# A change to a kernel

A Trainium2 kernel in Tile. Each change is traced through the code before it is run; then its result is given, and at the end why.

## The kernel

This version passes the check below. Parts that the changes do not touch are left out, as marked.

~~~python
from contextlib import ExitStack
import numpy as np
import concourse.bass as bass
import concourse.tile as tile
from concourse import mybir
from concourse._compat import with_exitstack
from concourse.masks import make_identity
F32 = mybir.dt.float32
I32 = mybir.dt.int32
AF = mybir.ActivationFunctionType
ALU = mybir.AluOpType
AX = mybir.AxisListType
PSUM = bass.MemoryType.PSUM
P = 128
D = 256
# ... lines 16 to 21 stand in the diff
    NB = a["x"].shape[0]
    NT = 2 * NB
    const = ctx.enter_context(tc.tile_pool(name="const", bufs=1))
    xp = ctx.enter_context(tc.tile_pool(name="xp", bufs=1))
    hp = ctx.enter_context(tc.tile_pool(name="hp", bufs=2))
    sp = ctx.enter_context(tc.tile_pool(name="sp", bufs=2))
    wp = ctx.enter_context(tc.tile_pool(name="wp", bufs=3))
    def weights(name):
        return wp.tile([P, 8192], F32, tag="w", name=name)
    def load_rows(w, at, name):
        c, e = a[name].shape[0] // P, a[name].shape[1]
        dst = w[:, at : at + c * e].rearrange("p (c e) -> p c e", c=c)
        nc.sync.dma_start(out=dst, in_=a[name].rearrange("(c p) e -> p c e", p=P))
        return dst
    def load_attention(which):
        w = weights(f"w_{which}")
        at = {n: load_rows(w, 2048 * i, f"{which}_{n}") for i, n in enumerate(("wv", "wq", "wk", "wo"))}
        return [at[n] for n in ("wq", "wk", "wv", "wo")]
    def load_const(name, shape, src, queue=nc.sync):
        t = const.tile(shape, F32, tag=name, name=name)
        queue.dma_start(out=t, in_=src)
        return t
    xs = []
# ... lines 45 to 56 left out
    dram = ctx.enter_context(tc.tile_pool(name="dram", bufs=1, space=bass.MemoryType.DRAM))
    def ctx_rows(b, pool, bufs=2):
# ... lines 59 to 63 left out
    ident = const.tile([P, P], F32, tag="ident", name="ident")
# ... lines 65 to 67 left out
    nc.gpsimd.affine_select(
        out=cneg, in_=cneg, compare_op=ALU.is_ge, fill=NEG, base=0,
        pattern=[[-1, P]], channel_multiplier=1,
    )
    tri3 = const.tile([P, 3, P], F32, tag="tri3", name="tri3")
    nc.gpsimd.memset(tri3, 1.0)
    for i in (0, 2):
        nc.gpsimd.affine_select(
            out=tri3[:, i, :], in_=tri3[:, i, :], compare_op=ALU.is_ge, fill=0.0, base=0,
            pattern=[[1, P]], channel_multiplier=-1,
# ... lines 78 to 115 left out
        on = "v" if eng is nc.vector else "g"
# ... lines 117 to 146 left out
    def transposed(h, psum, tag, **kw):
        ps = psum.tile([P, 2, S], F32, tag=tag, name="ps_hT", **kw)
        for c in range(2):
            for t in range(2):
                nc.tensor.transpose(
                    ps[:, c, t * P : (t + 1) * P], h[:, t, c * P : (c + 1) * P], ident
                )
        return ps
    def two_k(ps, lhsT, rhs):
        for c in range(2):
            nc.tensor.matmul(ps, lhsT=lhsT(c), rhs=rhs(c), start=(c == 0), stop=(c == 1))
    def out_proj(b, psum, zT, wo, n):
        po = psum.tile([P, 2, D], F32, tag="mm", name="po")
        for t in range(2):
            for c in range(n):
                nc.tensor.matmul(
                    po[:, t, :], lhsT=zT(c)[:, t * P : (t + 1) * P], rhs=wo(c),
                    start=(c == 0), stop=(c == n - 1),
                )
        nc.vector.tensor_tensor(xs[b], xs[b], po, ALU.add)
    def staggered(steps):
        live = []
        steps = iter(steps)
        while True:
# ... lines 171 to 182 stand in the diff
                rows = slice(64 * j, 64 * j + 64)
                nc.tensor.matmul(
                    sc[:, j, at : at + ks], lhsT=qk[rows, 0, qs], rhs=qk[rows, 1, 0:ks],
                    start=True, stop=True,
                )
        blocks = sc[:, :, 0:384].rearrange("p j (a k) -> p j a k", a=3)
        nc.vector.tensor_tensor(
# ... lines 190 to 197 stand in the diff
            for j in range(2):
                nc.scalar.activation(
                    pr[:, j, sl], sc[:, j, sl], AF.Exp, bias=nmx[:, qt, j : j + 1],
# ... lines 201 to 206 stand in the diff
                ALU.mult,
            )
        return pr
    def pair_T(psum, tag, bufs, pT, blocks, copy):
        tr = psum.tile([P, 512], F32, tag=tag, name="tr", bufs=bufs)
        for src, at in blocks:
            nc.tensor.transpose(tr[:, at : at + P], src, ident)
        copy(pT, tr[:, 0 : P * len(blocks)])
    def causal_pair_av(av, v, pT):
        for j in range(2):
            nc.tensor.matmul(
                av[64 * j : 64 * j + 64, :], lhsT=v(0, j), rhs=pT[:, j, 0:S],
                start=True, stop=False,
            )
        for j in range(2):
            nc.tensor.matmul(
                av[64 * j : 64 * j + 64, P:S], lhsT=v(1, j), rhs=pT[:, j, S:384],
# ... lines 224 to 227 left out
    def context4(b, pool, mm, wk, wv, kt, vt, cpool=None):
        ct = ctx_rows(b, cpool or pool, 3 if cpool else 2)
        yield
        ps = mm([P, 2, S], "ps_k4")
# ... lines 232 to 237 left out
        ps = mm([P, 2, D], "ps_v4")
# ... lines 239 to 244 left out
    def fill(gens, n, ahead=1):
        for _ in range(n):
            while gens and next(gens[0], 0) == 0:
                gens.pop(0)
                if len(gens) > ahead:
                    next(gens[ahead])
    rt_stack = ctx.enter_context(ExitStack())
    rt = rt_stack.enter_context(tc.tile_pool(name="rt", bufs=1, side="right"))
    NSLOT = 8 * NB * S
    gates = rt.tile([P, NT, 2], F32, tag="gates", name="gates")
    hots = rt.tile([P, NT, 2, 8], F32, tag="hots", name="hots")
    slots = rt.tile([P, NT, 2], F32, tag="slots", name="slots")
    rows = rt.tile([P, NT, 2], I32, tag="rows", name="rows")
    count = rt.tile([P, 8], F32, tag="count", name="count")
    first = rt.tile([P, 8], F32, tag="first", name="first")
    num = rt.tile([P, NT], F32, tag="num", name="num")
    ones = rt.tile([P, P], F32, tag="ones", name="ones")
    nc.gpsimd.memset(count, 0.0)
    for e in range(8):
        nc.gpsimd.memset(first[:, e : e + 1], float(e * NB * S - 1))
    nc.gpsimd.iota(rows, pattern=[[P, NT], [0, 2]], base=0, channel_multiplier=1)
    nc.vector.tensor_copy(num, rows[:, :, 0])
# ... lines 267 to 272 stand in the diff
        pool = st.enter_context(tc.tile_pool(name="s01", bufs=2))
        psum = st.enter_context(tc.tile_pool(name="p01", bufs=2, space=PSUM))
        nw = pool.tile([P, D], F32, tag="nw", name="nw", bufs=1)
        nc.sync.dma_start(out=nw, in_=a["m_nw"].partition_broadcast(P))
        gw = pool.tile([P, 2, 8], F32, tag="gw", name="gw", bufs=1)
        nc.sync.dma_start(out=gw, in_=a["m_gw"].rearrange("(c p) e -> p c e", p=P))
        b2 = pool.tile([8, D], F32, tag="b2", name="b2", bufs=1)
        nc.sync.dma_start(out=b2, in_=a["m_b2"])
        bo0 = pool.tile([P, D], F32, tag="bo0", name="bo0", bufs=1)
        nc.sync.dma_start(out=bo0, in_=a["a0_bo"].partition_broadcast(P))
        zero = pool.tile([P, NSLOT // P], F32, tag="zT", name="zero", bufs=8)
        nc.gpsimd.memset(zero, 0.0)
# ... lines 285 to 287 left out
        def mm_tile(shape, name):
            return psum.tile(shape, F32, tag="mm", name=name, bufs=4)
# ... lines 290 to 305 left out
            hTs[l, b] = hp.tile([P, 2, S], F32, tag="hT", name="hT")
# ... lines 307 to 316 left out
        def project(l, b, hp, i):
# ... lines 318 to 320 left out
                    mm_tile([P, 2, S], "ps_qk"),
                    pool.tile([P, 2, S], F32, tag="qk", name="qk", bufs=2),
                )
            ps, qk = qks[l, b, hp]
# ... lines 325 to 337 left out
        def scores(l, b, hp):
            _, qk = qks.pop((l, b, hp))
# ... lines 340 to 343 left out
            sc = psum.tile([P, 2, 2, S], F32, tag="sc", name="sc", bufs=2)
            for t in range(2):
                for j in range(2):
                    part = slice(64 * j, 64 * j + 64)
# ... lines 348 to 351 left out
            nmx = pool.tile([P, 2, 2], F32, tag="nmx", name="nmx", bufs=4)
            sm = pool.tile([P, 2, 2], F32, tag="sm", name="sm", bufs=4)
            pr = prs[l, b, hp] = pool.tile([P, 2, 2, S], F32, tag="pr", name="pr", bufs=4)
# ... lines 355 to 374 left out
                    pTs[l, b, hp] = pool.tile([P, 2, 384], F32, tag="pT", name="pT", bufs=2)
# ... lines 376 to 379 left out
                    pTs[l, b, hp] = pool.tile([P, 2, 2, S], F32, tag="pT", name="pT", bufs=2)
# ... lines 381 to 385 left out
            pair_T(psum, "mm", 4, pT, blocks, nc.scalar.copy if l and j else nc.vector.tensor_copy)
# ... lines 387 to 389 left out
            av = mm_tile([P, S], "av")
# ... lines 391 to 401 left out
            zT = zTs[l, b, hp] = pool.tile([P, S], F32, tag="zT", name="zT", bufs=8)
# ... lines 403 to 407 left out
            po = mm_tile([P, D], "po")
# ... lines 409 to 418 left out
        def route(b):
# ... lines 420 to 447 left out
            lgp = psum.tile([P, 2, 8], F32, tag="mm", name="lgp", bufs=4)
# ... lines 449 to 484 left out
            pp = psum.tile([P, 2, 2, 8], F32, tag="mm", name="pp", bufs=4)
# ... lines 486 to 490 left out
            at = pool.tile([P, 2, 8], F32, tag="at", name="at", bufs=1)
# ... lines 492 to 497 left out
            sl = pool.tile([P, 2, 2, 8], F32, tag="sl", name="sl", bufs=1)
# ... lines 499 to 504 left out
            for t in range(2):
                for k in range(2):
                    nc.gpsimd.indirect_dma_start(
                        out=perms[2 * t + k],
                        out_offset=bass.IndirectOffsetOnAxis(ap=si[:, t, k : k + 1], axis=0),
                        in_=num[:, 2 * b + t : 2 * b + t + 1], in_offset=None,
                    )
            cps = psum.tile([8, 2, P], F32, tag="mm", name="cps", bufs=4)
# ... lines 513 to 517 left out
            pb = psum.tile([P, 2, D], F32, tag="mm", name="pb", bufs=4)
# ... lines 519 to 532 left out
        def step(n):
            at = [duos[n - k] if 0 <= n - k < len(duos) else None for k in range(4)]
            new, sc, tr, av = at
# ... lines 536 to 565 left out
            for i, x in enumerate(rest):
                x()
                if i >= 1 and trs:
                    trs.pop(0)()
            for x in trs:
                x()
            for g in list(routing):
                if next(g, 0) == 0:
                    routing.remove(g)
            if n >= 4 and n - 4 < len(duos) and duos[n - 4][0] == 1 and duos[n - 4][2] == 3:
                routing.append(route(duos[n - 4][1]))
                next(routing[-1])
        with tc.manual_schedule(engines={mybir.EngineType.PE}):
            prepare(0, 0)
            rows_T(0, 0)
            values(0, 0, 0)
            n = 0
            early = []
            while n < len(duos) + 4 or routing:
                if n == 2:
# ... lines 586 to 591 stand in the diff
                    w4 = []
                    for name, cols in (("x1_wqk", slice(D, 2 * D)), ("x1_wv", slice(0, D))):
                        w = pool.tile([P, 2, D], F32, tag="v", name="w4", bufs=6)
                        nc.sync.dma_start(
                            out=w, in_=a[name][:, cols].rearrange("(c p) e -> p c e", p=P)
                        )
                        w4.append(w)
                    early = [
                        context4(b, pool, mm_tile, *w4, ("qk", 2), ("v", 6))
                        for b in range(EARLY)
                    ]
                    next(early[0])
                    next(early[1])
# ... lines 605 to 608 left out
    ve_stack = ctx.enter_context(ExitStack())
    vep = ve_stack.enter_context(tc.tile_pool(name="vep", bufs=1, side="right"))
# ... lines 611 to 617 left out
    with ExitStack() as st:
        pool = st.enter_context(tc.tile_pool(name="s2", bufs=2))
        psum = st.enter_context(tc.tile_pool(name="p2", bufs=2, space=PSUM))
        w34 = weights("w34")
# ... lines 622 to 631 left out
        def once(shape, name, dt=F32):
            return pool.tile(shape, dt, tag=name, name=name, bufs=1)
# ... lines 634 to 642 left out
        nc.gpsimd.iota(ti, pattern=[[1, NTILE]], base=0, channel_multiplier=0)
# ... lines 644 to 650 left out
        nc.gpsimd.iota(nthi, pattern=[[0, 1]], base=0, channel_multiplier=1)
        nc.vector.tensor_copy(nth, nthi)
        for hf in range(2):
            for q in range(4):
                part = slice(NT * q, NT * q + NT)
                nc.gpsimd.memset(own[part, hf, 4 * hf + q : 4 * hf + q + 1], 1.0)
                nc.gpsimd.memset(off[part, hf : hf + 1], 1024.0 * (4 * hf + q))
        for q in range(1, 4):
            part = slice(NT * q, NT * q + NT)
            nc.vector.tensor_scalar(nth[part, :], nth[part, :], float(-NT * q), None, ALU.add)
        nt = once([P, 8], "nt")
        lim = once([P, NT], "lim")
        big = once([P, 8, NT], "big")
# ... lines 664 to 730 left out
        def expert_tile(i):
            g = pool.tile([P, D], F32, tag="g", name="g", bufs=6)
            nc.gpsimd.indirect_dma_start(
                out=g, out_offset=None, in_=hd,
                in_offset=bass.IndirectOffsetOnAxis(ap=tok[:, i : i + 1], axis=0),
# ... lines 736 to 763 left out
            po = psum.tile([P, D], F32, tag="o", name="po", bufs=2)
            for f in range(4):
                nc.tensor.matmul(
                    po, lhsT=hg[:, f, :], rhs=w_moe[1][:, bass.ds(o + 256 * f, 256)],
# ... lines 768 to 772 left out
        with tc.manual_schedule(engines={mybir.EngineType.PE}):
# ... lines 774 to 776 left out
    def load_ffn(gate):
        w_ve, w_oe = weights("w_ve"), weights("w_oe")
        for w in (w_ve, w_oe):
            nc.gpsimd.tensor_copy(w[0:1, :].rearrange("p (n k) -> p n k", k=256)[:, :, 0], gate)
        for g in range(4):
            at = w_ve[:, 2048 * g : 2048 * (g + 1)].rearrange("p (k c f) -> p k c f", k=2, c=2)
            for k in range(2):
                nc.sync.dma_start(
                    out=at[:, k], in_=a["f_ve"][2 * g + k].rearrange("(c p) f -> p c f", p=P)
                )
            nc.sync.dma_start(
                out=w_oe[:, 2048 * g : 2048 * (g + 1)].rearrange("p (e d) -> p e d", e=8),
                in_=a["f_oe"][g].rearrange("e p d -> p e d"),
            )
        w_ffn.extend((w_ve, w_oe))
    SETS = [(b, m, o) for b in range(NB) for m in range(2) for o in range(2)]
    def normalised(tr, out_, m, o, pool, least):
        dn = pool.tile([P, 2, 4], F32, tag="dn", name="dn", bufs=2)
        if least is None:
            nc.vector.reciprocal(dn, tr[:, :, :, 16])
        else:
            nc.vector.tensor_scalar(dn, tr[:, :, :, 16], least, None, ALU.max)
            nc.vector.reciprocal(dn, dn)
        nc.vector.tensor_tensor(
# ... lines 801 to 807 stand in the diff
        nc.gpsimd.memset(w, 0.0)
        nms.append(w)
    with ExitStack() as st:
        pool = st.enter_context(tc.tile_pool(name="s3", bufs=2))
        psum = st.enter_context(tc.tile_pool(name="p3", bufs=4, space=PSUM))
# ... lines 813 to 816 left out
        def mm3(shape, name):
            return psum.tile(shape, F32, tag="mm", name=name, bufs=4)
        def gather3(b):
            for t in range(2):
                for r in range(2):
                    y = ys3[b, t, r] = pool.tile([P, D], F32, tag="y", name="y", bufs=4)
                    nc.gpsimd.indirect_dma_start(
                        out=y, out_offset=None, in_=yd,
                        in_offset=bass.IndirectOffsetOnAxis(
                            ap=rows[:, 2 * b + t, r : r + 1], axis=0
# ... lines 827 to 851 left out
            hTs[b] = hp.tile([P, 2, S], F32, tag="hT", name="hT")
# ... lines 853 to 863 left out
            ons[b] = pool.tile([P, 2, D], F32, tag="on", name="on", bufs=2)
        def project3(b, m):
# ... lines 866 to 870 left out
            qk = pool.tile([P, 2, S], F32, tag="qk", name="qk", bufs=2)
# ... lines 872 to 874 left out
        def features3(b, m):
            qk, ex = qks[b, m]
# ... lines 877 to 881 left out
        def scores3(b, m, o):
            qk, ks = qks[b, m]
            at = ats[b, m, o] = pool.tile([P, 12, P], F32, tag="at", name="at", bufs=3)
            scs = [psum.tile([P, 2, 512], F32, tag="sc", name="sc", bufs=2) for _ in range(2)]
# ... lines 886 to 938 left out
        def output3(b):
            po = pos3[b] = mm3([P, 2, D], "po")
# ... lines 941 to 954 left out
        def step3(s):
            def at_(k):
                return SETS[k] if 0 <= k < len(SETS) else None
# ... lines 958 to 983 left out
            if q == 3:
                if 0 <= b - 1 < NB:
                    out_T(b - 1)
                if b + 1 < NB:
                    values3(b + 1)
        with tc.manual_schedule(engines={mybir.EngineType.PE, mybir.EngineType.DVE}):
            for g in late[:3]:
                next(g)
# ... lines 992 to 996 left out
            fill(late, 8, 2)
            for s in range(-3, len(SETS) + 7):
                step3(s)
                fill(late, 3 if s < 0 else 1, 2)
                if s == 10:
# ... lines 1002 to 1008 stand in the diff
            for t in range(2):
# ... lines 1010 to 1018 stand in the diff
        gt = gp.tile([P, 16, 8], F32, tag="gt", name="gt")
        gtf = gt.rearrange("p a e -> p (a e)")
        nc.vector.tensor_scalar(gtf, ps.rearrange("p t e -> p (t e)"), -80.0, None, ALU.max)
        nc.scalar.activation(gtf, gtf, AF.Exp, scale=-1.0)
# ... lines 1023 to 1036 stand in the diff
        for t in range(2):
            nc.tensor.transpose(
                ps[:, t, :], gm[:, t, :, :].rearrange("p h e -> p (h e)"), ident
            )
        gmT = gp.tile([64, S], F32, tag="gmT", name="gmT")
        nc.scalar.copy(gmT, ps.rearrange("p t s -> p (t s)"))
        gd = gds5[b] = dram.tile([64, S], F32, tag="gd", name="gd", bufs=2)
        nc.sync.dma_start(out=gd, in_=gmT)
    with ExitStack() as st:
        pool = st.enter_context(tc.tile_pool(name="s4", bufs=2))
        psum = st.enter_context(tc.tile_pool(name="p4", bufs=2, space=PSUM))
        bv1 = pool.tile([P, D], F32, tag="bv1", name="bv1", bufs=1)
# ... lines 1049 to 1051 left out
        def mm4(shape, name):
            return psum.tile(shape, F32, tag="mm", name=name, bufs=2)
        def sc4():
            return [psum.tile([P, 2, 2, S], F32, tag="sc", name="sc", bufs=3) for _ in range(2)]
# ... lines 1056 to 1078 left out
            hTs[b] = hp.tile([P, 2, S], F32, tag="hT", name="hT")
# ... lines 1080 to 1091 left out
        def scores4(b, m, o):
            q, k, nm = qs[b, m], k4s[b][:, m], nms[2 * m + o]
            scs = sc4()
            for t in range(2):
                for j in range(4):
                    part = slice(32 * j, 32 * j + 32)
# ... lines 1098 to 1115 left out
        def exps4(b, m, o):
            q, k = qs[b, m], k4s[b][:, m]
            scs = sc4()
            for t in range(2):
                for j in range(4):
                    part = slice(32 * j, 32 * j + 32)
# ... lines 1122 to 1125 left out
            pT = pTs[b, m, o] = pool.tile([P, 4, 2, S], F32, tag="pT", name="pT", bufs=2)
            for i in range(2):
                nc.scalar.activation(pT[:, 2 * i : 2 * i + 2], scs[i], AF.Exp)
        def weighted4(b, m, o):
            pT = pTs.pop((b, m, o))
# ... lines 1131 to 1139 left out
        def finish4(b, m, o):
# ... lines 1141 to 1143 left out
            tr = mm4([P, 2, 4, 32], "tr_z")
# ... lines 1145 to 1155 left out
        def step4(s):
            def at_(k):
                return SETS[k] if 0 <= k < len(SETS) else None
            if at_(s):
                scores4(*SETS[s])
            if at_(s - 3):
                weighted4(*SETS[s - 3])
            if at_(s - 2):
                exps4(*SETS[s - 2])
            if at_(s - 1):
                maxima4(*SETS[s - 1])
            if s % 2 == 0 and at_(s + 2):
                project4(*SETS[s + 2][:2])
            if s % 4 == 1 and s // 4 + 1 < NB:
                rows4(s // 4 + 1)
            if s % 4 == 3 and s // 4 + 2 < NB:
                prepare4(s // 4 + 2)
            if s % 4 == 1 and s // 4 + 1 < NB:
                keys4(s // 4 + 1)
            if s % 4 == 3 and s // 4 + 1 < NB:
                values4(s // 4 + 1)
            if s % 4 == 0 and 0 <= s // 4 - 2 < NB:
                statistics5(s // 4 - 2)
            if at_(s - 4):
# ... lines 1180 to 1190 stand in the diff
        pool = st.enter_context(tc.tile_pool(name="s5", bufs=2))
        psum = st.enter_context(tc.tile_pool(name="p5", bufs=1, space=PSUM))
        w_ve, w_oe = w_ffn
        wve = [w_ve[:, 2048 * g : 2048 * (g + 1)] for g in range(4)]
# ... lines 1195 to 1215 stand in the diff
                    out=gr[64 * j : 64 * j + 64].rearrange("p e s -> p (e s)"),
                    in_=gds5[b][8 * h : 8 * h + 8, :]
                    .rearrange("e s -> (e s)")
                    .partition_broadcast(64),
# ... lines 1220 to 1250 stand in the diff
                    ut[:, es, :], gr[:, es, :], av.unsqueeze(1).to_broadcast([P, 4, S]), ALU.mult
                )
            yield 5
            if hp == 0:
                pos[b] = psum.tile([P, 2, 512], F32, tag="po", name="po", bufs=1)
            po = pos[b][:, :, 0:D]
            for t in range(2):
                for e in range(8):
                    nc.tensor.matmul(
                        po[:, t, :], lhsT=ut[:, e, t * P : (t + 1) * P], rhs=woe[hp][:, e, :],
                        start=(hp == 0 and e == 0), stop=(hp == 3 and e == 7),
                    )
# ... lines 1263 to 1277 stand in the diff
    nb = i["x"].shape[0]
    def heads_last(w):
        return c(w.transpose(1, 0, 2).reshape(D, -1))
    def columns(v):
        return c(v.reshape(-1, P).T)
    wqkv = i["L1_attn_w_qkv"]
    return {
        "x": c(i["x"]),
        "ctxT": c(i["ctx_1024"].reshape(nb * S, D).T),
# ... lines 1287 to 1290 left out
        "a0_wo": c(i["L0_attn_Wo"].reshape(1024, D)),
# ... lines 1292 to 1338 left out
~~~

## The check

Each version is built for the chip and then run in the instruction-level simulator with its race detector on. The run must end, and the outputs must be finite and agree with the reference within bounds. A version can fail by a data race, a semaphore race, a deadlock, NaN or inf, wrong values, a read of memory that it has not written, or a refusal by the build. The simulator fills memory that was never written with NaN and refuses most reads of bytes that still belong to an earlier tile. Tile gives a tile its slot at its first write; tiles of one tag take their slots in the order in which the code first writes them, while other ready work may be reordered; a deadlock over slots is found when the kernel is built. The race detector takes semaphore waits and drains, with what follows from them, as order. Queue order serves between TensorE's matmuls and transposes, except in the row-tile case below; on another engine it does not order a compute instruction's write after an earlier compute instruction's read, whatever the distance. It also counts as data races, when nothing orders them, two engines on one PSUM bank and 32-partition quadrant, reads included; two matmuls from different row tiles of one tiling mode into one bank and quadrant; and two Pool instructions in which different Q7 cores both read or both write the same 16 partitions, the cores being counted from each operand's start partition. A wait on an engine's compute instruction covers its earlier compute instructions. Most reads of SBUF or PSUM bytes last written under another tensor's name are refused, padding included.

## Change 1, to the kernel above

~~~diff
--- before.py
+++ after.py
@@ -16,6 +16,7 @@
 S = 256
 NEG = -3.0e38
 EARLY = 2
+NDENSE = 3
 @with_exitstack
 def decoder(ctx: ExitStack, tc: tile.TileContext, a: dict, out: bass.AP):
     nc = tc.nc
@@ -171,12 +172,15 @@
             new = next(steps, None)
             if new is None and not live:
                 return
-            live += [[k, g] for k, g in new or ()]
-            live.sort(key=lambda x: x[0])
-            for x in live:
-                x[0] = next(x[1], None)
-            live = [x for x in live if x[0] is not None]
-    def causal_pair(pool, psum, qk, bufs=2, keep=3):
+            advance(live, new or ())
+    def advance(live, new, between=lambda: None):
+        live += [[k, g] for k, g in new]
+        live.sort(key=lambda x: x[0])
+        for x in live:
+            x[0] = next(x[1], None)
+            between()
+        live[:] = [x for x in live if x[0] is not None]
+    def causal_pair(pool, psum, qk, bufs=2, keep=3, small=None):
         sc = psum.tile([P, 2, 512], F32, tag="sc", name="sc", bufs=bufs)
         for qs, ks, at in ((slice(0, P), P, 0), (slice(P, S), S, P)):
             for j in range(2):
@@ -190,8 +194,8 @@
             blocks[:, :, 0::2, :], blocks[:, :, 0::2, :],
             cneg.unsqueeze(1).unsqueeze(1).to_broadcast([P, 2, 2, P]), ALU.add,
         )
-        nmx = pool.tile([P, 2, 2], F32, tag="nmx", name="nmx", bufs=keep)
-        sm = pool.tile([P, 2, 2], F32, tag="sm", name="sm", bufs=keep)
+        nmx = pool.tile([P, 2, 2], F32, tag="nmx", name="nmx", bufs=small or keep)
+        sm = pool.tile([P, 2, 2], F32, tag="sm", name="sm", bufs=small or keep)
         pr = pool.tile([P, 2, 384], F32, tag="pr", name="pr", bufs=keep)
         for qt, sl in ((0, slice(0, P)), (1, slice(P, 384))):
             nc.vector.tensor_reduce(nmx[:, qt, :], sc[:, :, sl], AX.X, ALU.max, negate=True)
@@ -201,6 +205,8 @@
                     accum_out=sm[:, qt, j : j + 1],
                 )
         nc.vector.reciprocal(sm, sm)
+        if small:
+            return pr, sm
         for qt, sl, n in ((0, slice(0, P), P), (1, slice(P, 384), S)):
             nc.gpsimd.tensor_tensor(
                 pr[:, :, sl], pr[:, :, sl], sm[:, qt, :].unsqueeze(2).to_broadcast([P, 2, n]),
@@ -267,6 +273,11 @@
     nc.gpsimd.memset(ones, 1.0)
     hd = dram.tile([NB * S, D], F32, tag="hd", name="hd")
     perms = [dram.tile([NSLOT, 1], F32, tag=f"perm{i}", name=f"perm{i}") for i in range(4)]
+    NSB = NB - NDENSE
+    NTS = 2 * NSB + 8
+    zds = [dram.tile([NTS * P, 64], F32, tag=f"zd{h}", name=f"zd{h}") for h in range(8)]
+    yds = [dram.tile([NTS * P, D], F32, tag=f"yo{h}", name=f"yo{h}") for h in range(8)]
+    zhs = [dram.tile([P, 4 * 64], F32, tag=f"zh{b}", name=f"zh{b}") for b in range(NSB)]
     hTs, vts, zTs, prs, pTs, qks, hs, cts, mks = {}, {}, {}, {}, {}, {}, {}, {}, {}
     w_moe = []
     with ExitStack() as st:
@@ -586,6 +597,11 @@
                     wts[1] = load_attention("x0")
                     for p in perms:
                         nc.sync.dma_start(out=p.rearrange("(p f) o -> p (f o)", p=P), in_=zero)
+                    for z in zds:
+                        nc.sync.dma_start(
+                            out=z.rearrange("(p n f) k -> p n (f k)", p=P, f=2),
+                            in_=zero[:, 0:P].unsqueeze(1).to_broadcast([P, NTS // 2, P]),
+                        )
                 if n == 4 * NB + 4:
                     load_moe()
                 if n == len(duos) - 1:
@@ -801,7 +817,7 @@
             out_.rearrange("p t (m j o k) -> p m o t j k", m=2, j=4, o=2)[:, m, o],
             tr[:, :, :, 0:16], dn.unsqueeze(3).to_broadcast([P, 2, 4, 16]), ALU.mult,
         )
-    nmp = ctx.enter_context(tc.tile_pool(name="nmp", bufs=1))
+    nmp = ve_stack.enter_context(tc.tile_pool(name="nmp", bufs=1, side="right"))
     nms = []
     for i in range(4):
         w = nmp.tile([P, 2, P], F32, tag=f"nm{i}", name=f"nm{i}", bufs=1)
@@ -1002,7 +1018,7 @@
                     load_ffn(xs[2][0:1, 0, 0:32])
     gp = ctx.enter_context(tc.tile_pool(name="gp", bufs=2))
     hTs5, gms5, gds5 = {}, {}, {}
-    def before5(b, mm):
+    def rows5(b, mm):
         h = normed(5, b)
         ps = mm([P, 2, S], "ps_hT")
         for c in range(2):
@@ -1010,9 +1026,15 @@
                 nc.tensor.transpose(
                     ps[:, c, t * P : (t + 1) * P], h[:, t, c * P : (c + 1) * P], ident
                 )
-        hT = hTs5[b] = hp.tile([P, 2, S], F32, tag="hT", name="hT")
+        if b < 12:
+            at = 512 * b if b < 8 else 2048 + 512 * b
+            hT = w34[:, at : at + 512].rearrange("p (c s) -> p c s", c=2)
+        else:
+            hT = hp.tile([P, 2, S], F32, tag="hT", name="hT")
+        hTs5[b] = hT
         nc.scalar.copy(hT, ps)
-        yield 6
+    def gates5(b, mm, gm, best=None):
+        hT = hTs5[b]
         ps = mm([P, 2, 64], "ps_g")
         for t in range(2):
             two_k(ps[:, t, :], lambda c: hT[:, c, t * P : (t + 1) * P], lambda c: wg[:, c, :])
@@ -1023,14 +1045,21 @@
         nc.vector.tensor_scalar(gtf, gtf, 1.0, None, ALU.add)
         nc.vector.reciprocal(gtf, gtf)
         m = gp.tile([P, 16], F32, tag="m", name="m")
-        nc.vector.tensor_reduce(m, gt, AX.X, ALU.max)
+        if best is None:
+            best = m
+        nc.vector.tensor_reduce(best, gt, AX.X, ALU.max)
         oh = gp.tile([P, 16, 8], F32, tag="oh", name="oh")
-        nc.vector.tensor_tensor(oh, gt, m.unsqueeze(2).to_broadcast([P, 16, 8]), ALU.is_equal)
+        nc.vector.tensor_tensor(oh, gt, best.unsqueeze(2).to_broadcast([P, 16, 8]), ALU.is_equal)
         nc.vector.tensor_tensor(oh, oh, rev.unsqueeze(1).to_broadcast([P, 16, 8]), ALU.mult)
         nc.vector.tensor_reduce(m, oh, AX.X, ALU.max)
         nc.vector.tensor_tensor(oh, oh, m.unsqueeze(2).to_broadcast([P, 16, 8]), ALU.is_equal)
+        nc.vector.tensor_tensor(gm.rearrange("p t h e -> p (t h) e"), oh, gt, ALU.mult)
+        return oh
+    def before5(b, mm):
+        rows5(b, mm)
+        yield 6
         gm = gms5[b] = gp.tile([P, 2, 8, 8], F32, tag="gm", name="gm")
-        nc.vector.tensor_tensor(gm.rearrange("p t h e -> p (t h) e"), oh, gt, ALU.mult)
+        gates5(b, mm, gm)
         yield 6
         yield 6
         ps = mm([64, 2, P], "ps_gT")
@@ -1180,11 +1209,10 @@
                 finish4(*SETS[s - 4])
         with tc.manual_schedule(engines={mybir.EngineType.PE}):
             prepare4(0)
-            first5 = before5(0, mm4)
             for s in range(-3, len(SETS) + 5):
                 step4(s)
-                if s >= len(SETS) - 1:
-                    next(first5, None)
+                if s in (len(SETS) + 1, len(SETS) + 3):
+                    rows5((s - len(SETS)) // 2, mm4)
     ve_stack.close()
     rt_stack.close()
     with ExitStack() as st:
@@ -1195,21 +1223,293 @@
         wve = [w.rearrange("p (k c f) -> p k c f", k=2, c=2) for w in wve]
         woe = [w_oe[:, 2048 * g : 2048 * (g + 1)].rearrange("p (e d) -> p e d", e=8) for g in range(4)]
         pos = {}
+        def once(shape, name, dt=F32):
+            return pool.tile(shape, dt, tag=name, name=name, bufs=1)
+        gms = once([P, NSB, 2, 8, 8], "gms")
+        for b in range(NSB):
+            gms5[b] = gms[:, b]
+        gval = once([P, 2 * NSB, 8], "gval")
+        rank = once([P, 2 * NSB, 8], "rank")
+        slots5 = once([P, 2 * NSB, 8], "slots5", I32)
+        count5 = once([P, 64], "count5")
+        nt5 = once([P, 64], "nt5")
+        tb5 = once([P, 8, 8], "tb5")
+        base5 = once([P, 8, 8], "base5")
+        tf5 = once([P, NTS], "tf5")
+        ti5 = once([P, NTS], "ti5", I32)
+        eoff5 = once([1, 8, NTS], "eoff5", I32)
+        nc.gpsimd.memset(count5, 0.0)
+        nc.gpsimd.memset(tb5, 0.0)
+        nc.gpsimd.iota(ti5, pattern=[[1, NTS]], base=0, channel_multiplier=0)
+        nc.vector.tensor_copy(tf5, ti5)
+        zu = once([P, 2048], "zu")
+        uts = [zu, w34[:, 6144:8192]]
+        grs = [w34[:, 0:2048], w34[:, 2048:4096]]
+        uts, grs = ([x.rearrange("p (e s) -> p e s", e=8) for x in y] for y in (uts, grs))
         def mm5(shape, name):
-            return psum.tile(shape, F32, tag="mm", name=name, bufs=3)
-        def pair5(b, hp):
-            hT, gm = hTs5[b], gms5[b]
+            return psum.tile(shape, F32, tag="mm", name=name, bufs=4)
+        def queries_keys(b, hp):
+            hT = hTs5[b]
             cols = slice(hp * P, (hp + 1) * P)
-            ps = psum.tile([P, 2, S], F32, tag="mm", name="ps_qk", bufs=3)
+            ps = mm5([P, 2, S], "ps_qk")
             for i in range(2):
                 two_k(ps[:, i, :], lambda c: wfqk[i][:, c, cols], lambda c: hT[:, c, :])
             qk = pool.tile([P, 2, S], F32, tag="qk", name="qk", bufs=2)
             nc.scalar.mul(qk[:, 0, :], ps[:, 0, :], 0.125)
             nc.scalar.copy(qk[:, 1, :], ps[:, 1, :])
+            return qk
+        def gated_values(b, hp, vv, t):
+            tv = pool.tile([P, 2, 8, 64], F32, tag="tv", name="tv", bufs=1)
+            for j in range(2):
+                ps = mm5([P, 8, 64], "ps_ve")
+                two_k(
+                    ps.rearrange("p e k -> p (e k)"),
+                    lambda c: hTs5[b][:, c, t * P : (t + 1) * P],
+                    lambda c: wve[hp][:, j, c, :],
+                )
+                nc.vector.tensor_tensor(
+                    tv[:, j], ps,
+                    gms5[b][:, t, 2 * hp + j, :].unsqueeze(2).to_broadcast([P, 8, 64]), ALU.mult,
+                )
+            nc.vector.tensor_tensor(tv[:, :, 0:4, :], tv[:, :, 0:4, :], tv[:, :, 4:8, :], ALU.add)
+            nc.vector.tensor_tensor(tv[:, :, 0:2, :], tv[:, :, 0:2, :], tv[:, :, 2:4, :], ALU.add)
+            nc.vector.tensor_tensor(vv[:, t], tv[:, :, 0, :], tv[:, :, 1, :], ALU.add)
+        def head_T(pr, pT, j):
+            pair_T(
+                psum, "mm", 4, pT[:, j], [(pr[:, j, i * P : (i + 1) * P], i * P) for i in range(3)],
+                nc.scalar.copy,
+            )
+        PAIRS = [(b, q) for q in range(4) for b in range(NSB)]
+        NS = len(PAIRS)
+        qks5, prs5, pTs5, vvs5, ohs5 = {}, {}, {}, {}, {}
+        def ranks5(b):
+            oh = ohs5.pop(b)
+            pp = mm5([P, 2, 2, 64], "pp5")
+            for i, w in enumerate((tri3[:, 0, :], ones5)):
+                nc.tensor.matmul(
+                    pp[:, i].rearrange("p t e -> p (t e)"), lhsT=w,
+                    rhs=oh.rearrange("p a e -> p (a e)"), start=True, stop=True,
+                )
+            at = gp.tile([P, 2, 64], F32, tag="gt", name="at5")
+            for t in range(2):
+                nc.vector.tensor_tensor(at[:, t, :], pp[:, 0, t, :], count5, ALU.add)
+                nc.vector.tensor_tensor(count5, pp[:, 1, t, :], count5, ALU.add)
+            at = at.rearrange("p t (h e) -> p (t h) e", e=8)
+            nc.vector.tensor_tensor(at, at, oh, ALU.mult)
+            nc.vector.tensor_reduce(
+                rank[:, 2 * b : 2 * b + 2, :].rearrange("p t h -> p (t h)"), at, AX.X, ALU.add
+            )
+        def plan5():
+            lim = ti5.bitcast(F32)[:, 0 : 2 * NSB]
+            nc.vector.tensor_scalar(lim, tf5[:, 0 : 2 * NSB], float(P), None, ALU.mult)
+            for i in range(2):
+                n = 32 * 2 * NSB
+                big = pool.tile([P, 1024], F32, tag="tv", name="big", bufs=1)[:, 0:n]
+                big = big.rearrange("p (a i) -> p a i", a=32)
+                part = slice(32 * i, 32 * i + 32)
+                nc.vector.tensor_tensor(
+                    big, count5[:, part].unsqueeze(2).to_broadcast([P, 32, 2 * NSB]),
+                    lim.unsqueeze(1).to_broadcast([P, 32, 2 * NSB]), ALU.is_gt,
+                )
+                nc.vector.tensor_reduce(nt5[:, part], big, AX.X, ALU.add)
+            ntv = nt5.rearrange("p (h e) -> p h e", e=8)
+            for e in range(7):
+                nc.vector.tensor_tensor(tb5[:, :, e + 1], tb5[:, :, e], ntv[:, :, e], ALU.add)
+            nc.vector.tensor_scalar(base5, tb5, float(P), -1.0, ALU.mult, ALU.add)
+            yield
+            for b0 in range(0, NSB, 7):
+                n = min(7, NSB - b0)
+                big = pool.tile([P, 1024], F32, tag="tv", name="big", bufs=1)[:, 0 : 128 * n]
+                big = big.rearrange("p (a h e) -> p a h e", h=8, e=8)
+                nc.vector.scalar_tensor_tensor(
+                    big, gms[:, b0 : b0 + n].rearrange("p b t h e -> p (b t) h e"), 0.0,
+                    base5.unsqueeze(1).to_broadcast([P, 2 * n, 8, 8]), ALU.is_gt, ALU.mult,
+                )
+                tt = slice(2 * b0, 2 * b0 + 2 * n)
+                sb = pool.tile([P, 112], F32, tag="ef", name="sb", bufs=1)[:, 0 : 16 * n]
+                sb = sb.rearrange("p (a h) -> p a h", h=8)
+                nc.vector.tensor_reduce(sb, big, AX.X, ALU.add)
+                nc.vector.tensor_tensor(slots5[:, tt, :], sb, rank[:, tt, :], ALU.add)
+                yield
+            for hp in range(4):
+                big = pool.tile([P, 1024], F32, tag="tv", name="big", bufs=1)
+                big = big[0:1, 0 : 16 * NTS].rearrange("p (h i e) -> p h i e", h=2, e=8)
+                nc.vector.tensor_tensor(
+                    big, tf5[0:1, :].unsqueeze(1).unsqueeze(3).to_broadcast([1, 2, NTS, 8]),
+                    tb5[0:1, 2 * hp : 2 * hp + 2, :].unsqueeze(2).to_broadcast([1, 2, NTS, 8]),
+                    ALU.is_ge,
+                )
+                ef = pool.tile([P, 112], F32, tag="ef", name="ef", bufs=1)
+                ef = ef[0:1, 0 : 2 * NTS].rearrange("p (h i) -> p h i", h=2)
+                nc.vector.tensor_reduce(ef, big, AX.X, ALU.add)
+                nc.vector.tensor_scalar(
+                    eoff5[:, 2 * hp : 2 * hp + 2, :], ef, -1.0, float(D), ALU.add, ALU.mult
+                )
+                yield
+        def scores5(b, hp):
+            prs5[b, hp] = causal_pair(pool, psum, qks5.pop((b, hp)), bufs=1, keep=2, small=4)
+        def heads5(b, hp, j):
+            if j == 0:
+                pTs5[b, hp] = pool.tile([P, 2, 384], F32, tag="pT", name="pT", bufs=2)
+            head_T(prs5[b, hp][0], pTs5[b, hp], j)
+        def values5(b, hp, t):
+            if t == 0:
+                vvs5[b, hp] = pool.tile([P, 2, 2, 64], F32, tag="vv", name="vv", bufs=2)
+            gated_values(b, hp, vvs5[b, hp], t)
+        zr_at, zrs = [0], {}
+        def zr_slot():
+            k = 256 * (zr_at[0] % 8)
+            zr_at[0] += 1
+            return zu[:, k : k + 256].rearrange("p (t j k) -> p t j k", t=2, j=2)
+        def outputs5(b, hp):
+            pT, vv, (_, sm) = pTs5.pop((b, hp)), vvs5.pop((b, hp)), prs5.pop((b, hp))
+            ps = mm5([P, 2, 2, 64], "ps_z")
+            for j in range(2):
+                nc.tensor.matmul(
+                    ps[:, 0, j, :], lhsT=pT[:, j, 0:P], rhs=vv[:, 0, j, :], start=True, stop=True
+                )
+                for k in range(2):
+                    nc.tensor.matmul(
+                        ps[:, 1, j, :], lhsT=pT[:, j, (k + 1) * P : (k + 2) * P],
+                        rhs=vv[:, k, j, :], start=(k == 0), stop=(k == 1),
+                    )
+            zsc = pool.tile([P, 2, 2], F32, tag="zsc", name="zsc", bufs=2)
+            nc.vector.tensor_tensor(
+                zsc, sm, gval[:, 2 * b : 2 * b + 2, 2 * hp : 2 * hp + 2], ALU.mult
+            )
+            zr = zrs[b, hp] = zr_slot()
+            nc.vector.tensor_tensor(
+                zr, ps, zsc.unsqueeze(3).to_broadcast([P, 2, 2, 64]), ALU.mult
+            )
+            if hp == 0:
+                nc.sync.dma_start(out=zhs[b], in_=zrs.pop((b, hp)).rearrange("p t j k -> p (t j k)"))
+        def back5(b):
+            zr = zrs[b, 0] = zr_slot()
+            nc.sync.dma_start(out=zr.rearrange("p t j k -> p (t j k)"), in_=zhs[b])
+        def scatter5(b, hp, t, last):
+            zr = zrs.pop((b, hp)) if last else zrs[b, hp]
+            for j in range(2):
+                h = 2 * hp + j
+                nc.gpsimd.indirect_dma_start(
+                    out=zds[h],
+                    out_offset=bass.IndirectOffsetOnAxis(
+                        ap=slots5[:, 2 * b + t, h : h + 1], axis=0
+                    ),
+                    in_=zr[:, t, j, :], in_offset=None,
+                )
+        def gather5(b, hp, t):
+            for j in range(2):
+                h = 2 * hp + j
+                g = pool.tile([P, D], F32, tag="g5", name="g5", bufs=4)
+                nc.gpsimd.indirect_dma_start(
+                    out=g, out_offset=None, in_=yds[h],
+                    in_offset=bass.IndirectOffsetOnAxis(ap=slots5[:, 2 * b + t, h : h + 1], axis=0),
+                )
+                nc.vector.tensor_tensor(xs[b][:, t, :], xs[b][:, t, :], g, ALU.add)
+            if hp == 3 and t == 1:
+                nc.sync.dma_start(out=out[b].rearrange("(t p) d -> p t d", p=P), in_=xs[b])
+        UNITS = [(q, j, g) for q in range(4) for g in range(NTS // 2) for j in range(2)]
+        z2s = []
+        for k in range(6):
+            z2 = once([P, 2, P], f"z2_{k}")
+            nc.gpsimd.memset(z2, 0.0)
+            z2s.append(z2)
+        zT2s = {}
+        done5 = {"loaded": 0, "transposed": 0, "out": 0}
+        def load2(u):
+            q, j, g = UNITS[u]
+            nc.sync.dma_start(
+                out=z2s[u % 6][:, :, 64 * j : 64 * j + 64],
+                in_=zds[2 * q + j][2 * P * g : 2 * P * (g + 1), :]
+                .rearrange("(i p) k -> p i k", p=P),
+            )
+        def transposed2(u):
+            ps = mm5([P, 2, P], "ps_z2")
+            for i in range(2):
+                nc.tensor.transpose(ps[:, i, :], z2s[u % 6][:, i, :], ident)
+            zT = zT2s[u] = pool.tile([P, 2, P], F32, tag="zT2", name="zT2", bufs=3)
+            nc.scalar.copy(zT, ps)
+        def expert_at(u):
+            q, j, g = UNITS[u]
+            return [
+                nc.tensor.value_load(
+                    eoff5[0:1, 2 * q + j, 2 * g + i : 2 * g + i + 1], min_val=0, max_val=7 * D
+                )
+                for i in range(2)
+            ]
+        def expert5(u, at):
+            q, j, g = UNITS[u]
+            zT = zT2s.pop(u)
+            po = mm5([P, 2, D], "po_t")
+            for i in range(2):
+                nc.tensor.matmul(
+                    po[:, i, :], lhsT=zT[:, i, :],
+                    rhs=w_oe[:, bass.ds(at[i] + 2048 * q, D)], start=True, stop=True,
+                )
+            y = pool.tile([P, 2, D], F32, tag="y5", name="y5", bufs=3)
+            nc.scalar.copy(y, po)
+            nc.sync.dma_start(
+                out=yds[2 * q + j][2 * P * g : 2 * P * (g + 1), :]
+                .rearrange("(i p) d -> p i d", p=P),
+                in_=y,
+            )
+        def loads5(s):
+            d = done5
+            while d["loaded"] < min(len(UNITS), d["transposed"] + 6):
+                if ready[UNITS[d["loaded"]][0]] > s:
+                    return
+                load2(d["loaded"])
+                d["loaded"] += 1
+        def unit5(s):
+            d = done5
+            u = d["out"]
+            if u >= min(quota[s], d["loaded"]):
+                return
+            while d["transposed"] <= u:
+                transposed2(d["transposed"])
+                d["transposed"] += 1
+            at = expert_at(u)
+            while d["transposed"] < min(u + 3, d["loaded"]):
+                transposed2(d["transposed"])
+                d["transposed"] += 1
+            expert5(u, at)
+            d["out"] += 1
+            loads5(s)
+        def step5(s, more):
+            def at_(k):
+                return PAIRS[k] if 0 <= k < NS else None
+            unit5(s)
+            if at_(s - 1):
+                scores5(*at_(s - 1))
+            unit5(s)
+            if at_(s):
+                qks5[at_(s)] = queries_keys(*at_(s))
+            unit5(s)
+            if at_(s - 2):
+                heads5(*at_(s - 2), 0)
+                values5(*at_(s - 2), 0)
+                unit5(s)
+                heads5(*at_(s - 2), 1)
+            if at_(s - 3):
+                outputs5(*at_(s - 3))
+            for x in more:
+                x()
+            unit5(s)
+            if at_(s - 2):
+                values5(*at_(s - 2), 1)
+                unit5(s)
+        def pair5(b, hp):
+            gm = gms5[b]
+            n = 4 * b + hp
+            qk = queries_keys(b, hp)
             yield 1
-            pr = causal_pair(pool, psum, qk, bufs=1)
+            pr = causal_pair(pool, psum, qk, bufs=1, keep=2, small=4)
+            pr, sm = pr
+            for qt, sl, w in ((0, slice(0, P), P), (1, slice(P, 384), S)):
+                for j in range(2):
+                    nc.scalar.mul(pr[:, j, sl], pr[:, j, sl], sm[:, qt, j : j + 1])
             yield 9
-            gr = pool.tile([P, 8, S], F32, tag="gr", name="gr", bufs=2)
+            gr = grs[n % 2]
             for j in range(2):
                 h = 2 * hp + j
                 nc.sync.dma_start(
@@ -1220,31 +1520,14 @@
                 )
             vv = pool.tile([P, 2, 2, 64], F32, tag="vv", name="vv", bufs=2)
             for t in range(2):
-                tv = pool.tile([P, 2, 8, 64], F32, tag="tv", name="tv", bufs=1)
-                for j in range(2):
-                    ps = psum.tile([P, 8, 64], F32, tag="mm", name="ps_ve", bufs=3)
-                    two_k(
-                        ps.rearrange("p e k -> p (e k)"),
-                        lambda c: hT[:, c, t * P : (t + 1) * P],
-                        lambda c: wve[hp][:, j, c, :],
-                    )
-                    nc.vector.tensor_tensor(
-                        tv[:, j], ps,
-                        gm[:, t, 2 * hp + j, :].unsqueeze(2).to_broadcast([P, 8, 64]), ALU.mult,
-                    )
-                nc.vector.tensor_tensor(tv[:, :, 0:4, :], tv[:, :, 0:4, :], tv[:, :, 4:8, :], ALU.add)
-                nc.vector.tensor_tensor(tv[:, :, 0:2, :], tv[:, :, 0:2, :], tv[:, :, 2:4, :], ALU.add)
-                nc.vector.tensor_tensor(vv[:, t], tv[:, :, 0, :], tv[:, :, 1, :], ALU.add)
+                gated_values(b, hp, vv, t)
             pT = pool.tile([P, 2, 384], F32, tag="pT", name="pT", bufs=2)
             for j in range(2):
-                pair_T(
-                    psum, "tr", 1, pT[:, j], [(pr[:, j, i * P : (i + 1) * P], i * P) for i in range(3)],
-                    nc.scalar.copy,
-                )
+                head_T(pr, pT, j)
                 yield 2 if j == 0 else 0
-            av = psum.tile([P, S], F32, tag="mm", name="av", bufs=3)
+            av = mm5([P, S], "av")
             causal_pair_av(av, lambda t, j: vv[:, t, j, :], pT)
-            ut = pool.tile([P, 8, S], F32, tag="ut", name="ut", bufs=2)
+            ut = uts[(n + 1) % 2]
             for g in range(2):
                 es = slice(4 * g, 4 * g + 4)
                 nc.vector.tensor_tensor(
@@ -1263,15 +1546,75 @@
             if hp == 3:
                 nc.vector.tensor_tensor(xs[b], xs[b], po, ALU.add)
                 nc.sync.dma_start(out=out[b].rearrange("(t p) d -> p t d", p=P), in_=xs[b])
-        def steps5():
-            for b in range(NB):
-                for hp in range(4):
-                    new = [(3, pair5(b, hp))]
-                    if hp == 2 and b + 1 < NB:
-                        new.append((6, before5(b + 1, mm5)))
-                    yield new
-        with tc.manual_schedule(engines={mybir.EngineType.PE}):
-            staggered(steps5())
+        DENSE = [(b, q) for b in range(NSB, NB) for q in range(4)]
+        END = NS + len(DENSE)
+        ready, quota, n = {}, [], 0
+        first = {0: 31, 1: 37, 2: 44, 3: 57}
+        for q in range(4):
+            ready[q] = first[q] - 1
+        for s in range(END + 20):
+            n = max([n] + [34 * q for q in range(4) if s >= first[q]])
+            q = max([q for q in range(4) if s >= first[q]], default=None)
+            if q is not None:
+                n = min(n + (9 if q == 3 else 6), 34 * (q + 1))
+            quota.append(n)
+        scat = {}
+        for b in range(NSB):
+            scat.setdefault(17 + b, []).append((b, 0))
+        for k in range(NSB, NS):
+            scat.setdefault(k + 4, []).append(PAIRS[k])
+        gath = {}
+        for q, first_step, per in ((0, 38, 2), (1, 51, 4), (2, 57, 6), (3, 62, 9)):
+            for i in range(2 * NSB):
+                gath.setdefault(first_step + i // per, []).append((i // 2, q, i % 2))
+        ones5 = once([P, P], "ones5")
+        nc.gpsimd.memset(ones5, 1.0)
+        live = []
+        plan = plan5()
+        def new_before(b):
+            return (6, before5(b, mm5))
+        with tc.manual_schedule(engines={mybir.EngineType.PE, mybir.EngineType.Pool}):
+            s = 0
+            while s < END or live or s <= max(gath):
+                more = []
+                if s < NSB:
+                    def gates(b=s):
+                        ohs5[b] = gates5(b, mm5, gms5[b], gval[:, 2 * b : 2 * b + 2, :]
+                                         .rearrange("p t h -> p (t h)"))
+                    more.append(gates)
+                if 0 <= s - 1 < NSB:
+                    more.append(lambda: ranks5(s - 1))
+                if s + 2 < NSB and s >= 0:
+                    more.append(lambda: rows5(s + 2, mm5))
+                for b, q in scat.get(s + 1, ()):
+                    if q == 0:
+                        back5(b)
+                sc, ga = list(scat.get(s, ())), list(gath.get(s, ()))
+                for t in range(2):
+                    for b, q in sc:
+                        scatter5(b, q, t, t == 1)
+                    for x in ga[t * len(ga) // 2 : (t + 1) * len(ga) // 2]:
+                        gather5(*x)
+                loads5(s)
+                if s < NS + 3:
+                    step5(s, more)
+                if s >= NSB:
+                    next(plan, None)
+                if s == NS - 4:
+                    advance(live, [new_before(NSB)])
+                elif live or NS <= s < END:
+                    new = []
+                    if NS <= s < END:
+                        b, q = DENSE[s - NS]
+                        new.append((3, pair5(b, q)))
+                        if q == 2 and b + 1 < NB:
+                            new.append(new_before(b + 1))
+                    def between():
+                        if s >= NS:
+                            unit5(s)
+                            unit5(s)
+                    advance(live, new, between)
+                s += 1
 def _layout(i):
     c = np.ascontiguousarray
     i = {k: np.asarray(v) for k, v in i.items()}
~~~

### Trace

1. Hunks in order.
- `NDENSE = 3`: new constant.
- `staggered` is split into `advance`; `causal_pair` gains `small`.
- `nmx` and `sm` take `bufs=small or keep`; `causal_pair` returns `pr, sm` early.
- New DRAM tiles `zds`, `yds`, `zhs`; `NSB = NB - 3`, `NTS = 2*NSB + 8`.
- At `n == 2`, broadcast DMAs from `zero[:, 0:P]` clear `zds`.
- `nmp` moves to `ve_stack`, right side.
- `before5` splits into `rows5` and `gates5`; `hT` for `b < 12` becomes a view of `w34`.
- Stage 4 calls `rows5(0)` and `rows5(1)` at its tail.
- Stage 5 gains a routed path: `gms`, `slots5`, `eoff5`, `zu`, views of `w34` as `grs` and `uts`, PSUM tag `mm` with 4 buffers, scatter, expert matmul, gather, and hand-set schedules `first`, `quota`, `scat`, `gath`.
- `pair5` scales `pr` on ScalarE; the PSUM tag `tr` goes; PE and Pool are under `manual_schedule`.

2. NB is not printed. `quota` counts 34 units per `q`, and `UNITS` holds `2*(NTS//2) = NTS` per `q`. So NTS = 34, NSB = 13, NB = 16, NS = 52, END = 64, 136 units. `max(gath)` = 62 + 25//9 = 64. `quota` has 84 entries, enough for the loop.

3. Clearing `zds`. NSLOT = 8*16*256 = 32768, so `zero` is [128, 256], set by `nc.gpsimd.memset(zero, 0.0)`. Each `zds` has 4352 rows = 128*17*2, giving [128, 17, 128], equal to the broadcast source. The Trainium skill, DMA: Bandwidth & Descriptors, allows a source that repeats. The `perms` DMAs read `zero` at the same point, so its life ends in the same step.

4. PSUM banks in `p5`: `mm` 4, `sc` [P,2,512] with `bufs=1` 2, `po` 2. The total is 8 of 8. Every `mm5` shape is at most 2 KiB. The matmul in `ranks5` writes 128 columns, each with `start=True, stop=True`, into disjoint columns. In `outputs5` the group `k = 0, 1` closes before the next start in that bank.

5. SBUF in `s5`, new: `gms` 6656 B, `gval`, `rank`, `slots5` 832 B each, `eoff5` 1088 B, `zu` 8192 B, `z2_*` 6144 B, `g5` 4096 B, `zT2` 3072 B, `y5` 6144 B, `ones5` 512 B, about 40 KiB. Removed: `gr` 16 KiB, `ut` 16 KiB, one `pr` 3 KiB, `nmp` 4 KiB. Growth is near zero, and the total cannot be formed from the printed lines.

6. Does `w34` stay alive without blocking tag `w` (3 slots)? `w_ve` and `w_oe` follow `w34`, so three tiles hold three slots. No printed `weights(...)` call comes after `load_ffn`. `hT` views cover 0..4095 for b = 0..7 and 6144..8191 for b = 8..11, skipping 4096..6143. The lines that fill and read `w34`, and the source of `wfqk` and `wg`, are left out. `rows5(0)` runs at s = len(SETS)+1, after the last `project4` (s+2 in range) and `values4`. All accesses are under one tile name, so Tile orders them.

7. Do `grs` and `uts[1]` overwrite live `hT`? The last `hT` read of b is `values5` at s = 39+b+2: b = 7 at 48, b = 11 at 52, b = 12 at 53. `grs` is first written by `pair5(13, 0)` on its third advance, s = 54. `uts[1]` is written later, with n = 52 giving `uts[1]`. `uts[0] = zu` is first written by n = 53 at about s = 57. The last scatter from `zu` is `scat[55]`. Both come after.

8. Tag `hT` in `hp` (2 slots): b = 12 is read until s = 53; b = 13 is written at s = 48. `new_before(14)` starts at s = 54 and takes the slot of b = 12. b = 13 is last read by `pair5(13, 3)` at s = 57, and b = 15 is written at s = 58. No cycle forms.

9. Routing tables. `gates5(b)` at s = b, `ranks5(b)` at s = b+1, `rows5(b)` at s = b-2. The last `ranks5(12)` is at s = 13 inside `step5`, and `next(plan, None)` follows it. Tags `oh` and `gt` have 2 slots: `oh(s)` is written while `oh(s-1)` is read right after; `gt(b)` is dead when `gates5` returns. `slots5` is complete at s = 15, `eoff5` at s = 19. The first scatter is s = 17 and the first `value_load` is s = 31. `lim` overlays `ti5` through a bitcast of the same tile, after `tf5` has copied it.

10. Index bounds. A head has 3328 tokens, so the sum of ceil(count/128) over 8 experts is at most 26+7 = 33 ≤ 34. `rank` is inclusive (`tri3[:, 0, :]` keeps the diagonal) and `base5 = 128*tb5 - 1`, so slots lie in 0..4223, below 4352. `ef` counts experts with `tb5 <= i`, 1..8, so `eoff5` lies in 0..1792 = 7*D. Gates are positive because of the clamp at -80, so `is_gt 0` picks the one hot expert. `big` needs 832, 896 and 544 of 1024 columns; `sb` needs 112 and `ef` 68 of 112.

11. The ring `zr_slot`, 8 slots. For q = 0, `outputs5` at s = 3..15 stores to `zhs[b]` at once. At s = 16..28 `back5(s-16)` and `outputs5(PAIRS[s-3])` each take a slot. `back5(b)` at s = 16+b is scattered at 17+b. Pair k is produced at k+3 and scattered at k+4. At most four slots are live, and reuse comes four steps later.

12. Loads against scatters. The last scatters are s = 29 (q = 0 and q = 1), 42 and 55. `ready` is 30, 36, 43, 56. Each is later.

13. Experts against gathers. For q = 0 quota runs 6, 12, .., 34 at s = 31..36. Each such step has six `unit5` calls, so 34 are out at s = 36, before `gath` 38. For q = 1: 40..68 at s = 37..42, gather from 51. For q = 2: 74..102 at s = 44..49, gather from 57. For q = 3 quota is 111, 120, 129, 136 at s = 57..60. `step5` has stopped, so units come from `between`, two per live generator. `pair5` has five yields and takes six advances, so six are live at s = 57: twelve calls. All 136 are out at s = 60, before 62. `loads5` after each unit keeps `loaded` six ahead of `transposed`. At s = 63 x[b] gathers continue, and s = 64 finishes b = 12 with its store.

14. `z2s[u % 6]`: `j = u % 2`, so each buffer always receives the same half and the other half stays zero from the memset. The matmul contracts all 128 rows; the zero half removes the other head. `zT2` holds at most u, u+1, u+2: three slots.

15. Values. The dense path multiplies `av` by `gr` and `vv` by `gm`. The routed path uses `gated_values` and `zsc = sm * gval`, the same two gate factors and 1/sum. `ps[:, 1]` pairs blocks 1 and 2 of `pT` with `vv[:, 0]` and `vv[:, 1]`, which is causal. `xs[b]` is gathered into only after all `rows5`. `w_oe` offset `256*e + 2048*q` matches `woe`.

16. Operands. `tensor_tensor` calls take at most one PSUM input; the Trainium skill, PSUM — Partial Sum Buffer, requires that. The fp32 add into I32 `slots5` is exact for integers below 4352. Scatter indices are unique within a DMA. The register-offset `rhs` has the form `bass.ds`, bounded by `max_val=7 * D`: 1792+6144+256 = 8192. `pr` with `keep=2`: pair k is read at k+3-1, so the slot is free for k+2 at s = k+3; `sm` lives to `outputs5` and has 4. In the dense phase `pr(n)` is read through its fourth advance (key 2); `pr(n+2)` is written at its second advance, the same step, key 1, before key 2. Recount: starts at s0, `pr` written s0+1, `head_T` j=0 at s0+2, j=1 at s0+3 under key 2; `pr(n+2)` is written at s0+3 under key 1, so ahead of that read in program order.

17. Following step 16. With two `pr` slots, `pr(n+2)` waits for the release of `pr(n)`, which needs the PE transposes of j=1. Those follow the `sc(n+2)` matmuls on PE, which need no `pr` slot. The copy after those transposes is `nc.scalar.copy`, and ScalarE is outside `manual_schedule`, so Tile may reorder it; release of `pr(n)` needs only PE. Between them on PE stand `unit5` matmuls needing ScalarE copies of `zT2`, also free to move ahead. No PE work before the transposes depends on `pr(n+2)`, and `mm` has four banks. The wait resolves.

18. Weighing. No certain fault was found. The possible ones, in order: a slot deadlock around `pr` in the dense phase, SBUF space, and unseen contents of `w34`. The riskiest new access is the overwrite of `w34` by `gr = grs[n % 2]`, closed by its first use at s = 54 after the last `values5` read. The forecast is a pass.

Verdict before the run: it passes the check (chance of passing: 66 in 100).

### Result

The version passed the check. It also gave the right result on a Trainium2 chip.

## Why change 1 passed

A near version deadlocked:

~~~text
DeadlockException: Deadlock detected!
Tile h_37438 (needed by I-37439, InstTensorScalarPtr from kernel.py::143) is waiting for a slot of tag 'h' (without tag= or offset=, a tile's tag is its name) of pool 'hp' (bufs=2); all of that tag's slots are held by h_35488, h_36294.
Tile sb_29352 (needed by I-29353, InstTensorReduce from kernel.py::1331) is waiting for a slot of tag 'tv' of pool 's5' (bufs=1); all of that tag's slots are held by big_29350.
Tile ps_qk_29448 (needed by I-29449, InstMatmult from kernel.py::158) is waiting for a slot of tag 'mm' of pool 'p5' (bufs=4); all of that tag's slots are held by ps_ve_29387, ps_ve_29391, ps_ve_29415, ps_ve_29419.
[cut]
~~~

From that version to this one:

~~~diff
--- before.py
+++ after.py
@@ -1327,5 +1327,5 @@
                 )
                 tt = slice(2 * b0, 2 * b0 + 2 * n)
-                sb = pool.tile([P, 1024], F32, tag="tv", name="sb", bufs=1)[:, 0 : 16 * n]
+                sb = pool.tile([P, 112], F32, tag="ef", name="sb", bufs=1)[:, 0 : 16 * n]
                 sb = sb.rearrange("p (a h) -> p a h", h=8)
                 nc.vector.tensor_reduce(sb, big, AX.X, ALU.add)
@@ -1340,6 +1340,6 @@
                     ALU.is_ge,
                 )
-                ef = pool.tile([P, 2 * NTS], F32, tag="ef", name="ef", bufs=1)
-                ef = ef[0:1, :].rearrange("p (h i) -> p h i", h=2)
+                ef = pool.tile([P, 112], F32, tag="ef", name="ef", bufs=1)
+                ef = ef[0:1, 0 : 2 * NTS].rearrange("p (h i) -> p h i", h=2)
                 nc.vector.tensor_reduce(ef, big, AX.X, ALU.add)
                 nc.vector.tensor_scalar(
~~~

The tight place is tag `tv` of pool `s5`, which has `bufs=1` and is shared by `gated_values` and by `big` in `plan5`. An instruction that reads a `tv` tile cannot also write a new `tv` tile. In `nc.vector.tensor_reduce(sb, big, AX.X, ALU.add)` the input `big` holds the only slot, so `sb` must live elsewhere. The passing line does that: `sb = pool.tile([P, 112], F32, tag="ef", name="sb", bufs=1)`. There `sb` is dead after the add into `slots5`, before the next `sb` or `ef` is written.

The near version gave `sb` the tag `tv`. The rule comes from the check's text and the message: a tile gets its slot at its first write, and the slot is freed after the holder's last access. The message names the pair: `sb_29352`, needed by an `InstTensorReduce`, waits for tag 'tv', held by `big_29350`, which that same reduce reads. The other waits likely follow. The next `tv` of `gated_values` gets no slot, so four `ps_ve` tiles keep all `mm` slots, `ps_qk_29448` waits, and `h_37438` waits behind PE. The `big` and `tv` tiles are safe in the passing kernel because each is fully read before the next is written. This version also gave the right result on the chip.

The trace in hindsight. Steps 11 to 13 and 17 carried the pass, but tags `tv` and `ef` were never checked for slots; step 10 counted only columns. False steps: step 13, "six are live at s = 57": besides the six pairs `before5(14)` is live too, seven generators, fourteen calls. Step 15, "only after all `rows5`", is too wide: the gathers start at s = 38, while `rows5` of b = 13, 14 and 15 runs at s = 48, 54 and 58; the gathers touch only b below 13, whose `rows5` calls are over by s = 10. Steps 2 (NB inferred), 5 and 6 rested on left-out lines; the result settles SBUF space, `w34` and the `pr` slots.

To carry over. When scratch tiles reuse a tag with `bufs=1`, check each instruction: a new output tile must not share that tag with an input it reads, and no read of a holder may wait on the next tile's write.
